# A change to a kernel

A Trainium2 kernel in raw Bass. Each change is traced through the code before it is run; then its result is given, and at the end why.

## The inputs

From the reference program:

~~~python
kernel_name = 'mk_adaln_d2_jaxref_r8_ace0a3'
~~~

The reference program's inputs, by name, type and shape:

~~~text
L0_attn_x: float32 [1, 1024, 512]
L0_attn_A_log: float32 [512, 16]
L0_attn_D: float32 [512]
L0_attn_x_proj_w: float32 [48, 512]
L0_attn_dt_proj_w: float32 [512, 16]
L0_attn_dt_proj_b: float32 [512]
L0_ffn_base_W: float32 [512, 512]
L0_ffn_base_b: float32 [512]
L0_ffn_router_W: float32 [15, 512]
L0_ffn_router_b: float32 [15]
L0_ffn_A: float32 [8, 16, 512]
L0_ffn_B: float32 [8, 512, 16]
L0_ffn_expert_map: int32 [15]
L0_c: float32 [1, 512]
L0_wmod: float32 [512, 3072]
L1_attn_w_attn: float32 [512, 1536]
L1_attn_b_attn: float32 [1536]
L1_attn_w_proj: float32 [512, 512]
L1_attn_b_proj: float32 [512]
L1_ffn_w_gate: float32 [1376, 512]
L1_ffn_w_up: float32 [1376, 512]
L1_ffn_w_down: float32 [512, 1376]
L1_c: float32 [1, 512]
L1_wmod: float32 [512, 3072]
~~~

## The kernel

This version passes the check below. Parts that the changes do not touch are left out, as marked.

~~~python
import math
from contextlib import ExitStack
import numpy as np
import concourse.bass as bass
from concourse import mybir
SQRT_HALF = 0.5 ** 0.5
P = 128
T, D = 1024, 512
NT, DC = T // P, D // P
HALF = 512
NS, RANK = 16, 16
E, R, NR = 8, 16, 15
NH, HD = 32, 16
GH = 4
NG = NH // GH
INTER = 1376
IC = (INTER + P - 1) // P
EPS = 1e-5
QK_ORDER = (0, 4, 1, 5, 2, 6, 3, 7)
QK_FIRST = 2
V_FIRST = 1
LEAD = 12
MAGIC = 12582912.0
LOW = -3e38
ATT_K = 96
ATT_R = 3
ATT_A = 24
ATT_S = ATT_K + ATT_A
ATT_ALL = ATT_S + ATT_R
PARTS_Q = (0, 0, 1, 1, 0, 2)
PARTS_K = (0, 1, 0, 1, 2, 0)
# ... lines 32 to 35 left out
ALU = mybir.AluOpType
ACT = mybir.ActivationFunctionType
AX = mybir.AxisListType.X
UNITS = (
# ... lines 40 to 49 left out
NU = len(UNITS)
FU = NU * GH
U_A = 3
SUNITS = tuple(u for i in range(NT) for u in
               [(None, i, kb) for kb in range(i // 4 * 4, i + 1)] + [(j, i, 0) for j in range(GH) if i >= 4])
SU = len(SUNITS)
assert SU == FU
S_ALL = NG * SU
S_PRO = SU + LEAD
T_AT = 4
S_RING, S_POS, T_POS = [], [], []
for n_ in range(S_ALL + 1):
    if (n_ % SU == T_AT and n_ > SU) or n_ == S_ALL:
        T_POS.append(len(S_RING))
        S_RING.append(("T", len(T_POS) - 1))
# ... lines 65 to 67 left out
C_BANK, B_BANK, DA_BANK = 4, 5, 6
def program(nc, a, out):
    ctx = ExitStack()
    with ctx:
        KB = 1024
        base = 16512
        def at(name, kb, shape, dt=F32, off=0):
            return nc.alloc_sbuf_tensor_at(name, shape, dt, offset=base + int(kb * KB) + off)
        x_tok = at("x_tok", 0, [P, NT, D])
        xn = at("xn", 16, [P, 2, D])
# ... lines 78 to 81 left out
        def tiny(name, shape, dt=F32):
            n = int(np.prod(shape[1:])) * (2 if dt == BF16 else 4)
            t = nc.alloc_sbuf_tensor_at(name, shape, dt, offset=base + small[0])
            small[0] += (n + 31) // 32 * 32
            assert small[0] <= 30 * KB
            return t
# ... lines 88 to 97 left out
        mv = tiny("mv", [P, NT, 2])
        veps = tiny("veps", [P, NT])
        rstd = tiny("rstd", [P, NT])
        mhalf = tiny("mhalf", [P, NT])
        nA = tiny("nA", [P, DC * NS])
        dtb = tiny("dtb", [P, DC])
        Dp = tiny("Dp", [P, DC])
        bqk = tiny("bqk", [P, 8])
        state = tiny("state", [P, DC * NS])
        wrk = at("wrk", 30, [P, 512])
        F_AT, H_AT, WP_AT, G_AT = 32, 80, 96, 104
        wmod = at("wmod", F_AT, [P, DC, 6 * D])
        wg = at("wg", F_AT, [P, DC, INTER])
        wu = at("wu", F_AT, [P, DC, INTER], off=DC * INTER * 4)
        OT = at("OT", F_AT + 43, [P, T])
        hT = at("hT", H_AT, [P, DC, T])
        AO = at("AO", H_AT, [P, NT, D])
        wproj = at("wproj", WP_AT, [P, DC, D])
        wbase = at("wbase", G_AT, [P, DC, D])
        war = at("war", G_AT + 8, [P, DC, E * R + NR])
        wlb = at("wlb", G_AT + 8, [P, D], off=2304)
        xpw = at("xpw", G_AT + 8, [P, DC, 64], off=2304 + 2048)
        dtw = at("dtw", G_AT + 8, [RANK, D], off=2304 + 2048 + 1024)
        wattn = at("wattn", G_AT + 16, [P, DC, 3 * D])
        dtT = at("dtT", G_AT + 40, [P, DC, T])
        uT = at("uT", G_AT + 56, [P, DC, T])
        RG = G_AT + 72
        sp_log = at("sp_log", RG, [P, DC, HALF])
        sp_exp = at("sp_exp", RG + 8, [P, DC, HALF])
        sp_w = at("sp_w", RG + 16, [P, DC, HALF])
        dBx = at("dBx", RG + 8, [P, DC, HALF])
        hs = at("hs", RG, [P, DC, HALF])
        hC = at("hC", RG + 16, [P, DC, HALF])
        C_sb = at("C_sb", RG + 24, [P, 2, HALF])
        dtin = at("dtin", RG + 24, [RANK, T])
        BCs = at("BCs", WP_AT + 4, [96, T], BF16)
        zb = at("zb", WP_AT + 6, [P, HALF], BF16)
        mid = at("mid", 16, [2 * NS, T], BF16)
        bcf = at("bcf", WP_AT, [2 * NS, T])
        lgt = at("lgt", RG, [P, NT, NR])
        prb = at("prb", RG + 1, [P, NT, NR])
        cmpg = at("cmpg", RG + 2, [P, NT, NR, NR])
        cmpe = at("cmpe", RG + 10, [P, NT, NR, NR])
        rank = at("rank", RG + 18, [P, NT, NR])
        wexp = at("wexp", RG + 19, [P, NT, E])
        lower = at("lower", RG + 20, [P, NR, NR])
        onehot = at("onehot", RG + 21, [P, E, NR])
        eidx = at("eidx", RG + 22, [P, E, NR])
        emapi = at("emapi", RG + 23, [P, NR], I32)
        emapf = at("emapf", RG + 23, [P, NR], F32, off=64)
        rb = at("rb", RG + 23, [P, NR], F32, off=128)
        rsum8 = at("rsum8", RG + 23, [P, 4, NT], F32, off=256)
        hw = at("hw", G_AT + 40, [P, NT, P])
        hwT = at("hwT", G_AT + 44, [P, T])
        yst = at("yst", G_AT + 48, [P, 2, D])
        bbc = at("bbc", G_AT + 52, [P, D])
        qkf = at("qkf", G_AT + 40, [P, 2, HALF])
        qkp = at("qkp", G_AT + 44, [P, 3, 3, HALF], BF16)
        vbc = at("vbc", 16, [P, D])
        V = at("V", G_AT + 70, [P, NT, NH, 32])
        prob = at("prob", G_AT, [P, 4, GH, HALF])
        stack = [at("stack0", G_AT + 54, [P, 2, GH, T], BF16), at("stack1", F_AT + 22, [P, 2, GH, T], BF16),
                 at("stack2", G_AT + 32, [P, 2, GH, T], BF16)]
        negm = at("negm", G_AT + 102, [P, P], BF16)
        mrow = at("mrow", 30, [P, NT, GH, NT])
        rr = at("rr", 31, [P, GH * NT])
        rd = at("rd", 31, [GH * NT, P], off=128)
        r3 = at("r3", G_AT + 53, [GH * NT, 3, P], BF16)
        rec = at("rec", 31, [P, 2, 4, GH], off=640)
        AOT = at("AOT", G_AT, [P, DC, T])
        bpc = at("bpc", 18, [P, D])
        f_e = at("f_e", G_AT, [P, 2, HALF])
        f_r = at("f_r", G_AT + 4, [P, 2, HALF])
        f_y = at("f_y", G_AT + 8, [P, 2, HALF])
        f_s = at("f_s", G_AT + 12, [P, 2, HALF])
        f_a = at("f_a", G_AT + 16, [P, 2, HALF])
        f_m = at("f_m", G_AT + 20, [P, 2, HALF])
        wd = at("wd", G_AT + 24, [P, IC, D])
        inter = at("inter", G_AT + 46, [P, IC, T], BF16)
        wdp = at("wdp", G_AT + 68, [P, 3, IC, D], BF16)
        ps = ctx.enter_context(nc.psum_tensor("ps", [P, 8, HALF], F32))
        parts_dram = nc.dram_tensor("parts_dram", (3, 2 * D, T), BF16, kind="Internal").ap()
        sems = {}
        def sem(name):
            if name not in sems:
                sems[name] = ctx.enter_context(nc.semaphore(name))
            return sems[name]
        for n in ("in_c in_x in_id in_misc in_l0 in_lf in_attn in_proj in_gate in_up in_down wd_p0 wd_p1 wd_p2 wd_r0 wd_r1 in_att "
                  "c_exp c_silu mod_acc mod_prod mod_mm mod_done mod_rest negA setup "
                  "ln_ve ln_rstd ln_norm ln_tr ln_hT "
                  "xp_mm xp_dt xp_bc dt_mm sp_e sp_w sp_act sp_lo sp_dve sp_free "
                  "b_mm c_mm c_evac da_done dbx_done scan_done st_done hc_done sum_done y_done ym yt "
                  "x0 ar_mm r_soft r_exp hw_done hw_tr hw_evac f0_mm f0_y x1 x1pre bias0 "
                  "qk_mm qk_evac qk_split v_mm v_done "
                  "s_mm m_done r_part rec_done r_rdy rt_mm rt_evac st_mm exp_done pv_done ot_evac ot_tr ao_done v_ones "
                  "aot_tr aot_evac pj_mm pj_y x2 x2pre bias1 "
                  "g_mm f_exp f_sgn f_y0 f_out dn_mm dn_y0 dn_sgn dn_y dn_done out_dma dchain pchain achain").split():
            sem(n)
        in_wm = [[sem(f"in_wm{l}{k}") for k in range(DC)] for l in range(2)]
        qk_wr = [sem(f"qk_wr{i}") for i in range(3)]
        stk = [sem(f"stk{i}") for i in range(3)]
        rrow = [sem(f"rrow{i}") for i in range(3)]
        S = sems
        block = ctx.enter_context(nc.Block())
        def half(h):
            return slice(h * HALF, (h + 1) * HALF)
        def tile(t):
            return slice(t * P, (t + 1) * P)
        def s_steps(t, k):
            return max(0, S_PRO * ((t - V_FIRST) * DC + k + 1) // ((NT - V_FIRST) * DC))
        def scan_turns(eng, body):
            for h in range(2):
                body(h, 0, h == 0, False)
                with eng.Fori(1, NS // 2 - 1) as m:
                    body(h, m, False, False)
                body(h, NS // 2 - 1, False, True)
        def M_of(i):
            return min(P, INTER - (i % IC) * P)
        @block.sync
        def _(sp):
            def load(dst, src, s):
                sp.dma_start(dst, src).then_inc(s, 16)
            load(cc[:], a["c"], S["in_c"])
# ... lines 221 to 246 left out
            def load_rows(s):
                for j in range(GH):
                    load(stack[s][ATT_K:ATT_S, 0, j, :].bitcast(U16), a["qconst"], S["in_att"])
                    load(stack[s][ATT_S:ATT_ALL, 1, j, :].bitcast(U16), a["kones"], S["in_att"])
# ... lines 251 to 255 left out
            def load_stack(g):
                for a_ in range(2):
                    pair = slice(2 * a_, 2 * a_ + 2)
                    for o, order in ((0, PARTS_Q), (1, PARTS_K)):
                        for b, part in enumerate(order):
                            at_ = o * D + (g * GH + a_ * 2) * HD
                            load(stack[g % 3][16 * b:16 * b + 16, o, pair, :],
                                 parts_dram[part, at_:at_ + 2 * HD, :].rearrange("(h d) t -> d h t", d=HD), stk[g % 3])
                    load(stack[g % 3][ATT_K:ATT_S, 1, pair, :].bitcast(U16),
                         a["alibi"][g * GH + 2 * a_:g * GH + 2 * a_ + 2, :, :].rearrange("h r t -> r h t"), stk[g % 3])
            for i in range(16):
# ... lines 267 to 273 left out
                for part in range(3):
                    sp.dma_start(parts_dram[part, ob * P:(ob + 1) * P, half(h)], qkp[:, i % 3, part, :]) \
                      .then_inc(qk_wr[i % 3], 16)
            for i in range(3):
                sp.wait_ge(qk_wr[i], 16 * 3 * len(range(i, 16, 3)))
            def load_shift(g):
                sp.wait_ge(S["rt_evac"], g + 1)
                for r in range(3):
                    load(stack[g % 3][ATT_S + r:ATT_S + r + 1, 0, :, :]
                         .rearrange("o h (i c) -> o (h i) c", c=P), r3[:, r, :], rrow[g % 3])
# ... lines 284 to 303 left out
        def _(pool):
            n = [0]
            def link(ins):
                n[0] += 1
                ins.then_inc(S["pchain"], 1)
                pool.wait_ge(S["pchain"], n[0])
            pool.memset(ones[:], 1.0).then_inc(S["setup"], 1)
            pool.memset(zb[:], 0.0).then_inc(S["setup"], 1)
            pool.memset(state[:], 0.0).then_inc(S["setup"], 1)
            link(pool.memset(mhalf[:], -0.5))
            def ln_rstd(l, h):
                pool.wait_ge(S["ln_ve"], 2 * l + h + 1)
                pool.tensor_tensor(rstd[:, 4 * h:4 * h + 4], veps[:, 4 * h:4 * h + 4], mhalf[:, 0:4], ALU.pow) \
                    .then_inc(S["ln_rstd"], 1)
            def pre_add(l, s, row):
                for t in range(NT):
                    pool.wait_ge(S["ln_norm"], NT * l + t + 1)
                    pool.tensor_tensor(x_tok[:, t, :], x_tok[:, t, :], row, ALU.add).then_inc(S[s], 1)
            ln_rstd(0, 0)
            ln_rstd(0, 1)
            for i in range(2 * DC):
                h, c = i // DC, i % DC
                if c == 0:
                    for c_ in range(DC):
                        pool.wait_ge(S["sp_e"], DC * h + c_ + 1)
                        pool.tensor_tensor(uT[:, c_, half(h)], sp_exp[:, c_, :], uT[:, c_, half(h)], ALU.subtract) \
                            .then_inc(S["sp_lo"], 1)
                pool.wait_ge(S["sp_dve"], i + 1)
                link(pool.tensor_tensor(dtT[:, c, half(h)], dtT[:, c, half(h)], sp_log[:, c, :], ALU.add))
                pool.tensor_tensor(uT[:, c, half(h)], dtT[:, c, half(h)], hT[:, c, half(h)], ALU.mult) \
                    .then_inc(S["sp_free"], 1)
            pool.wait_ge(S["sp_free"], 2 * DC)
            def scan(h, m, first_, last):
                for o in range(2):
                    N = m * 2 + (16 * h + o)
                    pool.wait_ge(S["c_evac"], N + 1)
                    for c in range(DC):
                        pool.wait_ge(S["scan_done"], N * DC + (c + 1))
                        if not (first_ and o == 0):
                            pool.wait_ge(S["sum_done"], N * DC + (c - 3))
                        pool.tensor_tensor(hC[:, c, :], hs[:, c, :], C_sb[:, o, :], ALU.mult) \
                            .then_inc(S["hc_done"], 1)
            scan_turns(pool, scan)
            ln_rstd(1, 0)
            ln_rstd(1, 1)
            pool.wait_ge(S["bias0"], 16 * 5 + 1)
            pre_add(1, "x1pre", bbc[:])
            pool.wait_ge(S["mod_prod"], 2)
            link(pool.tensor_tensor(wmod[:, 0, :], wmod[:, 0, :], wmod[:, 1, :], ALU.add))
            pool.wait_ge(S["mod_prod"], DC)
            link(pool.tensor_tensor(wmod[:, 2, :], wmod[:, 2, :], wmod[:, 3, :], ALU.add))
            pool.tensor_tensor(wmod[:, 0, :], wmod[:, 0, :], wmod[:, 2, :], ALU.add).then_inc(S["mod_acc"], 1)
            ln_rstd(2, 0)
            ln_rstd(2, 1)
            pool.wait_ge(S["x1"], NT)
            pool.memset(V[:, :, :, HD:32], 1.0).then_inc(S["v_ones"], 1)
            pool.wait_ge(S["bias1"], 16 * 2 + 1)
            pre_add(2, "x2pre", bpc[:])
            ln_rstd(3, 0)
            ln_rstd(3, 1)
            for i in range(IC + 1):
                for part, k in ((0, i), (1, i - 1)):
                    if 0 <= k < IC:
                        M = M_of(k)
                        pool.wait_ge(S[f"wd_p{part}"], k + 1)
                        pool.tensor_tensor(wd[0:M, k, :], wd[0:M, k, :], wdp[0:M, part, k, :], ALU.subtract) \
                            .then_inc(S[f"wd_r{part}"], 1)
        @block.scalar
        def _(act):
            n = [0]
            def link(ins):
                n[0] += 1
                ins.then_inc(S["achain"], 1)
                act.wait_ge(S["achain"], n[0])
            A_ = act.activation
            act.preload_act_table_set("natural_log_exp_and_others")
            act.wait_ge(S["in_c"], 16)
            A_(ce[:], cc[:], ACT.Exp, scale=-1.0).then_inc(S["c_exp"], 1)
            def ln_out(l, layer, jshift, jscale, halves=(0, 1)):
                for h in halves:
                    act.wait_ge(S["ln_tr"], NT * l + 4 * h + 4)
                    if h == 0:
                        act.wait_ge(S["mod_done"], layer + 1)
                    for c in range(DC):
                        A_(hT[:, c, half(h)], ps[:, 4 * h + c, :], ACT.Identity,
                           scale=modc[:, layer, jscale, c:c + 1], bias=modc[:, layer, jshift, c:c + 1]) \
                            .then_inc(S["ln_hT"], 1)
            act.wait_ge(S["in_misc"], 16 * 6)
            A_(nA[:], nA[:], ACT.Exp).then_inc(S["negA"], 1)
            ln_out(0, 0, 0, 1)
            for h in range(2):
                for c in range(DC):
                    i = DC * h + c
                    act.wait_ge(S["dt_mm"], i + 1)
                    if h:
                        act.wait_ge(S["sp_free"], c + 1)
                    link(A_(sp_log[:, c, :], ps[:, 4 * h + c, :], ACT.Abs, bias=dtb[:, c:c + 1]))
                    link(A_(sp_exp[:, c, :], sp_log[:, c, :], ACT.Exp, scale=-1.0))
                    A_(uT[:, c, half(h)], sp_exp[:, c, :], ACT.Square, scale=SQRT_HALF).then_inc(S["sp_e"], 1)
                for c in range(DC):
                    act.wait_ge(S["sp_w"], DC * h + c + 1)
                    A_(sp_log[:, c, :], sp_w[:, c, :], ACT.Ln).then_inc(S["sp_act"], 1)
            act.wait_ge(S["sp_free"], 2 * DC)
            act.wait_ge(S["negA"], 2)
            def scan(h, m, first_, last):
                for o in range(2):
                    N = m * 2 + (16 * h + o)
                    act.wait_ge(S["c_mm"], N + 1)
                    if not first_:
                        act.wait_ge(S["hc_done"], N * DC - 4)
                    A_(C_sb[:, o, :], ps[:, C_BANK, :], ACT.Copy).then_inc(S["c_evac"], 1)
                    for c in range(DC):
                        if not (first_ and o == 0 and c < 2):
                            act.wait_ge(S["scan_done"], N * DC + (c - 1))
                        A_(ps[:, DA_BANK + c % 2, :], dtT[:, c, half(h)], ACT.Exp,
                           scale=nA[:, bass.ds(m * 2 + (o + c * NS), 1)]).then_inc(S["da_done"], 1)
            scan_turns(act, scan)
            ln_out(1, 0, 3, 4)
            for k in range(DC):
                act.wait_ge(in_wm[1][k], 16)
                A_(wmod[:, k, :], wmod[:, k, :], ACT.Identity, scale=sc[:, 1, k:k + 1]).then_inc(S["mod_prod"], 1)
            act.wait_ge(S["r_soft"], 1)
            A_(prb[:], lgt[:], ACT.Exp).then_inc(S["r_exp"], 1)
            for b in range(2):
                act.wait_ge(S["hw_tr"], 4 * b + 4)
                A_(hwT[:, half(b)], ps[:, b, :], ACT.Copy).then_inc(S["hw_evac"], 1)
            ln_out(2, 1, 0, 1, (0,))
            for i in range(16):
                if i == QK_FIRST:
                    ln_out(2, 1, 0, 1, (1,))
                act.wait_ge(S["qk_mm"], i + 1)
                if i >= 2:
                    act.wait_ge(S["qk_split"], i - 1)
                ob = QK_ORDER[i % 8]
                A_(qkf[:, i % 2, :], ps[:, i % 4, :], ACT.Identity, bias=bqk[:, ob:ob + 1],
                   scale=1.0 / HD if ob < DC else 1.0).then_inc(S["qk_evac"], 1)
            def evacuate(g, b):
                act.wait_ge(S["pv_done"], g * NU + (U_A + 1 if b == 0 else NU))
                if g:
                    act.wait_ge(S["ot_tr"], 2 * (g - 1) + b + 1)
                A_(OT[:, half(b)], ps[:, 6 + b, :], ACT.Copy).then_inc(S["ot_evac"], 1)
            for F in range(NG * FU):
                g, f = F // FU, F % FU
                u, j = F // GH, F % GH
                act.wait_ge(S["st_mm"], F + 1)
                if j == 0 and u >= 4:
                    act.wait_ge(S["pv_done"], u - 3)
                A_(prob[:, u % 4, j, :], ps[:, 3 + F % 3, :], ACT.Exp).then_inc(S["exp_done"], 1)
                if g and f == 4:
                    evacuate(g - 1, 1)
                if f == 20:
                    evacuate(g, 0)
            evacuate(NG - 1, 1)
            for h in range(2):
                act.wait_ge(S["aot_tr"], 4 * h + 4)
                for c in range(DC):
                    A_(AOT[:, c, half(h)], ps[:, 4 * h + c, :], ACT.Copy).then_inc(S["aot_evac"], 1)
            ln_out(3, 1, 3, 4, (0,))
            for i in range(2 * IC):
# ... lines 463 to 465 left out
                M = min(P, INTER - ib * P)
                for part in range(3):
                    k = i - part
                    if 0 <= k < IC:
                        if part == 0 and k == 0:
                            act.wait_ge(S["in_down"], 32)
                        if part:
                            act.wait_ge(S[f"wd_r{part - 1}"], k + 1)
                        A_(wdp[0:M_of(k), part, k, :], wd[0:M_of(k), k, :], ACT.Copy).then_inc(S[f"wd_p{part}"], 1)
                act.wait_ge(S["g_mm"], i + 1)
                if i >= 2:
                    act.wait_ge(S["f_y0"], i - 1)
                link(A_(f_e[0:M, s, :], ps[0:M, 2 * s, :], ACT.Exp, scale=-1.0))
                link(A_(f_e[0:M, s, :], f_e[0:M, s, :], ACT.Ln, bias=1.0))
                A_(f_e[0:M, s, :], f_e[0:M, s, :], ACT.Exp, scale=-1.0).then_inc(S["f_exp"], 1)
                act.wait_ge(S["f_y0"], i + 1)
                if i >= 2:
                    act.wait_ge(S["f_out"], i - 1)
                A_(f_s[0:M, s, :], f_y[0:M, s, :], ACT.Sign).then_inc(S["f_sgn"], 1)
            for t in range(NT):
                act.wait_ge(S["dn_y0"], t + 1)
                if t >= 2:
                    act.wait_ge(S["dn_y"], t - 1)
                A_(f_s[:, t % 2, :], f_y[:, t % 2, :], ACT.Sign).then_inc(S["dn_sgn"], 1)
        @block.tensor
        def _(pe):
            mm = pe.matmul
            def ln_transpose(l, h):
                for t in range(4 * h, 4 * h + 4):
                    pe.wait_ge(S["ln_norm"], NT * l + t + 1)
                    for c in range(DC):
                        ins = pe.transpose(ps[:, 4 * h + c, (t % 4) * P:(t % 4 + 1) * P],
                                           xn[:, t % 2, c * P:(c + 1) * P], identf[:])
                    ins.then_inc(S["ln_tr"], 1)
            def modulations(layer, cols, rows, bank):
                pe.wait_ge(S["mod_acc"], layer + 1)
                for j in cols:
                    for c in range(DC):
                        ins = mm(ps[:, bank, j * DC + c:j * DC + c + 1], wmod[:, 0, j * D + c * P:j * D + (c + 1) * P],
                           ones[:, 0:1], start=True, stop=True)
                for r, j in enumerate(rows):
                    ins = mm(ps[:, bank + 1 + r, :], ones[:], wmod[:, 0, j * D:(j + 1) * D], start=True, stop=True)
                ins.then_inc(S["mod_mm"], 1)
            pe.wait_ge(S["in_id"], 16)
            pe.wait_ge(S["setup"], 3)
            ln_transpose(0, 0)
            modulations(0, (0, 1), (), 6)
            pe.wait_ge(S["mod_done"], 1)
            ln_transpose(0, 1)
            pe.wait_ge(S["in_l0"], 32)
            for h in range(2):
                pe.wait_ge(S["ln_hT"], 4 * h + 4)
                for k in range(DC):
                    ins = mm(ps[0:64, 4 * h, :], xpw[:, k, :], hT[:, k, half(h)], start=(k == 0), stop=(k == DC - 1))
                ins.then_inc(S["xp_mm"], 1)
                pe.wait_ge(S["xp_dt"], h + 1)
                for c in range(DC):
                    mm(ps[:, 4 * h + c, :], dtw[:, c * P:(c + 1) * P], dtin[:, half(h)], start=True, stop=True) \
                        .then_inc(S["dt_mm"], 1)
            pe.wait_ge(S["sp_dve"], 2)
            pe.wait_ge(S["sp_e"], 2)
            modulations(0, (2, 3, 4), (5,), 0)
            def broadcast(h, n, guarded):
                if guarded:
                    pe.wait_ge(S["dbx_done"], n * DC + 16 * h * DC)
                mm(ps[:, B_BANK, :], sel[:, bass.ds(n, 1)].to_broadcast([96, P]), BCs[:, half(h)],
                   start=True, stop=True).then_inc(S["b_mm"], 1)
                if guarded:
                    pe.wait_ge(S["c_evac"], n + 16 * h)
                mm(ps[:, C_BANK, :], sel[:, bass.ds(n + NS, 1)].to_broadcast([96, P]), BCs[:, half(h)],
                   start=True, stop=True).then_inc(S["c_mm"], 1)
            def scan(h, m, first_, last):
                if isinstance(m, int) and m == 0:
                    if h == 0:
                        pe.wait_ge(S["in_misc"], 16 * 6)
                        pe.wait_ge(S["xp_bc"], 2)
                        pe.wait_ge(S["sp_dve"], 2 * DC)
                        pe.wait_ge(S["sp_act"], 2 * DC)
                        pe.wait_ge(S["mod_rest"], 1)
                    else:
                        pe.wait_ge(S["x0"], 4)
                    for c in range(DC):
                        mm(ps[:, c, :], zb[:, 0:P], zb[:], start=True, stop=False, skip_group_check=True)
                    broadcast(h, 0, h > 0)
                for o in range(2):
                    N = m * 2 + (16 * h + o)
                    for c in range(DC):
                        if c == 1 and not (last and o == 1):
                            broadcast(h, m * 2 + (1 + o), True)
                        pe.wait_ge(S["hc_done"], N * DC + (c + 1))
                        mm(ps[:, c, :], identf[:], hC[:, c, :], start=False, stop=False,
                           skip_group_check=True).then_inc(S["sum_done"], 1)
                if last:
                    for c in range(DC):
                        ins = mm(ps[:, c, :], zb[:, 0:P], zb[:], start=False, stop=True, skip_group_check=True)
                    ins.then_inc(S["y_done"], 1)
                    pe.wait_ge(S["ym"], 4 * h + 4)
                    for t in range(4):
                        for c in range(DC):
                            ins = pe.transpose(ps[:, t, c * P:(c + 1) * P],
                                               dtT[:, c, (4 * h + t) * P:(4 * h + t + 1) * P], identf[:])
                        ins.then_inc(S["yt"], 1)
            scan_turns(pe, scan)
            pe.wait_ge(S["x0"], NT)
# ... lines 570 to 578 left out
            def base_out(t):
                for k in range(DC):
                    mm(ps[:, 4 + t % 4, :], hT[:, k, tile(t)], wbase[:, k, :], start=(k == 0), stop=False)
            def lora_out(t):
                mm(ps[:, 4 + t % 4, :], hwT[:, tile(t)], wlb[:], start=False, stop=True).then_inc(S["f0_mm"], 1)
            for t in range(4):
                base_out(t)
# ... lines 586 to 600 left out
            for i in range(16):
# ... lines 602 to 608 left out
                for k in range(DC):
                    ins = mm(ps[:, i % 4, :], wattn[:, k, ob * P:(ob + 1) * P], hT[:, k, half(h)],
                             start=(k == 0), stop=(k == DC - 1))
                ins.then_inc(S["qk_mm"], 1)
            def ring_free(pos):
                if pos >= 3:
                    what, k = S_RING[pos - 3]
                    if what == "S":
                        pe.wait_ge(S["m_done"], k + 1)
                    else:
                        pe.wait_ge(S["rt_evac"], k + 1)
            def shift_transpose(g):
                ring_free(T_POS[g])
                pe.wait_ge(S["r_rdy"], g + 1)
                pe.transpose(ps[0:GH * NT, T_POS[g] % 3, 0:P], rr[:], identf[:]).then_inc(S["rt_mm"], 1)
            def scores(n):
                g, (j, i, kb) = n // SU, SUNITS[n % SU]
                if n % SU == T_AT and g:
                    shift_transpose(g - 1)
                if n % SU == 0:
# ... lines 629 to 634 left out
                if j is None:
                    for j_ in range(GH):
                        ins = mm(ps[:, bank, tile(j_)], qk[0:ATT_S, 0, j_, tile(i)], qk[0:ATT_S, 1, j_, tile(kb)],
                                 start=True, stop=kb < i)
                        if kb == i:
                            ins = mm(ps[:, bank, tile(j_)], negm[:], identb[:], start=False, stop=True)
                else:
                    ins = mm(ps[:, bank, :], qk[0:ATT_S, 0, j, tile(i)], qk[0:ATT_S, 1, j, 0:HALF], start=True, stop=True)
                ins.then_inc(S["s_mm"], 1)
            def transposed_scores(F):
# ... lines 645 to 651 left out
                for kb, q0, w, col in UNITS[u]:
                    diag = q0 == kb * P
                    ins = mm(ps[:, bank, col:col + w], qk[0:ATT_ALL, 1, j, tile(kb)], qk[0:ATT_ALL, 0, j, q0:q0 + w],
                             start=True, stop=not diag)
                    if diag:
                        ins = mm(ps[:, bank, col:col + P], identb[:], negm[:], start=False, stop=True)
                ins.then_inc(S["st_mm"], 1)
            def weighted_values(U, piece):
                g, u = U // NU, U % NU
                if piece == 0:
                    if u == 0 and g:
                        pe.wait_ge(S["ao_done"], 2 * g - 1)
                    if u == 2 and g:
                        pe.wait_ge(S["ao_done"], 2 * g)
                    pe.wait_ge(S["exp_done"], GH * (U + 1))
                kb, q0, w, col = UNITS[u][piece]
                b = q0 // HALF
                for j in range(GH):
                    ins = mm(ps[32 * j:32 * j + 32, 6 + b, q0 % HALF:q0 % HALF + w],
                             V[:, kb, g * GH + j, :], prob[:, U % 4, j, col:col + w],
                             start=(kb == 0), stop=(u == NU - 1 or (u == U_A and b == 0)), skip_group_check=True)
                if piece == len(UNITS[u]) - 1:
                    ins.then_inc(S["pv_done"], 1)
            def back(g, b):
                pe.wait_ge(S["ot_evac"], 2 * g + b + 1)
                for t in range(4):
                    ins = pe.transpose(ps[:, 6 + b, tile(t)], OT[:, (4 * b + t) * P:(4 * b + t + 1) * P], identf[:])
                ins.then_inc(S["ot_tr"], 1)
# ... lines 680 to 695 left out
            for F in range(NG * FU):
# ... lines 697 to 702 left out
                transposed_scores(F)
                if U >= 0 and 0 <= j - 2 < len(UNITS[U % NU]):
                    weighted_values(U, j - 2)
                if g and f == 8:
                    back(g - 1, 1)
                if f == 24:
# ... lines 709 to 720 left out
            for t in range(NT):
                pe.wait_ge(S["aot_evac"], 4 if t < 4 else 8)
                for k in range(DC):
                    ins = mm(ps[:, t, :], AOT[:, k, tile(t)], wproj[:, k, :], start=(k == 0), stop=(k == DC - 1))
# ... lines 725 to 729 left out
            for i in range(2 * IC):
# ... lines 731 to 734 left out
                M = M_of(i)
# ... lines 736 to 738 left out
                for b, w in ((0, wg), (1, wu)):
                    for k in range(DC):
                        ins = mm(ps[0:M, 2 * s + b, :], w[:, k, ib * P:ib * P + M], hT[:, k, half(h)],
                                 start=(k == 0), stop=(k == DC - 1))
                ins.then_inc(S["g_mm"], 1)
            pe.wait_ge(S["wd_p2"], IC)
            for t in range(NT):
# ... lines 746 to 748 left out
                for k in range(IC):
                    M = M_of(k)
                    for part in range(3):
                        ins = mm(ps[:, 4 + t % 4, :], inter[0:M, k, tile(t)], wdp[0:M, part, k, :],
                                 start=(k == 0 and part == 0), stop=(k == IC - 1 and part == 2))
                ins.then_inc(S["dn_mm"], 1)
        @block.vector
        def _(v):
            n = [0]
            def link(ins):
                n[0] += 1
                ins.then_inc(S["dchain"], 1)
                v.wait_ge(S["dchain"], n[0])
            ts, tt, stt = v.tensor_scalar, v.tensor_tensor, v.scalar_tensor_tensor
            def ln_stats(tiles):
                for t in tiles:
                    v.bn_stats(stats[:, t, :], x_tok[:, t, :]).then_inc(S["dchain"], 1)
                    n[0] += 1
            def ln_var(h):
                v.wait_ge(S["dchain"], n[0])
                for t in range(4 * h, 4 * h + 4):
                    v.bn_aggr(mv[:, t, :], stats[:, t, :]).then_inc(S["dchain"], 1)
                    n[0] += 1
                v.wait_ge(S["dchain"], n[0])
                ts(veps[:, 4 * h:4 * h + 4], mv[:, 4 * h:4 * h + 4, 1], EPS, None, ALU.add).then_inc(S["ln_ve"], 1)
            def ln_norm(l, h):
                v.wait_ge(S["ln_rstd"], 2 * l + h + 1)
                for t in range(4 * h, 4 * h + 4):
                    if not (l == 0 and t < 2):
                        v.wait_ge(S["ln_tr"], NT * l + t - 1)
                    ts(xn[:, t % 2, :], x_tok[:, t, :], mv[:, t, 0:1], rstd[:, t:t + 1], ALU.subtract, ALU.mult) \
                        .then_inc(S["ln_norm"], 1)
            def mod_sum(layer):
                v.wait_ge(in_wm[layer][0], 16)
                link(ts(wmod[:, 0, :], wmod[:, 0, :], sc[:, layer, 0:1], None, ALU.mult))
                for k in range(1, DC):
                    v.wait_ge(in_wm[layer][k], 16)
                    ins = stt(wmod[:, 0, :], wmod[:, k, :], sc[:, layer, k:k + 1], wmod[:, 0, :], ALU.mult, ALU.add)
                    if k < DC - 1:
                        link(ins)
                ins.then_inc(S["mod_acc"], 1)
            def gate(dst, src, tmp):
                link(ts(tmp, src, 0.0, 2.0, ALU.is_ge, ALU.mult))
                link(stt(dst, tmp, 1.0, src, ALU.subtract, ALU.mult))
                link(ts(dst, dst, 0.25, None, ALU.max))
                link(stt(dst, tmp, 1.0, dst, ALU.subtract, ALU.mult))
# ... lines 795 to 810 left out
            for h in range(2):
                v.wait_ge(S["xp_mm"], h + 1)
                link(v.tensor_copy(dtin[:, half(h)], ps[0:RANK, 4 * h, :]))
                v.tensor_copy(bcf[:, half(h)], ps[32:64, 4 * h, :]).then_inc(S["xp_dt"], 1)
            v.wait_ge(S["negA"], 1)
            v.wait_ge(S["in_misc"], 16 * 6)
            link(ts(bqk[:, 0:4], bqk[:, 0:4], 1.0 / HD, None, ALU.mult))
            ts(nA[:], nA[:], -1.0, None, ALU.mult).then_inc(S["negA"], 1)
            def split_bc(h):
                b, m_ = bcf[:, half(h)], mid[:, half(h)]
                v.wait_ge(S["xp_dt"], h + 1)
                link(v.tensor_copy(BCs[0:32, half(h)], b))
                link(tt(b, b, BCs[0:32, half(h)], ALU.subtract))
                link(v.tensor_copy(m_, b))
                link(v.tensor_copy(BCs[32:64, half(h)], m_))
                link(tt(b, b, m_, ALU.subtract))
                v.tensor_copy(BCs[64:96, half(h)], b).then_inc(S["xp_bc"], 1)
            for h in range(2):
                for c in range(DC):
                    v.wait_ge(S["sp_e"], DC * h + c + 1)
                    ts(sp_w[:, c, :], sp_exp[:, c, :], 1.0, None, ALU.add).then_inc(S["sp_w"], 1)
                split_bc(h)
                for c in range(DC):
                    ts(dtT[:, c, half(h)], ps[:, 4 * h + c, :], dtb[:, c:c + 1], 0.0, ALU.add, ALU.max)
                    v.wait_ge(S["sp_act"], DC * h + c + 1)
                    link(stt(sp_w[:, c, :], sp_w[:, c, :], 1.0, sp_exp[:, c, :], ALU.subtract, ALU.subtract))
                    link(tt(sp_log[:, c, :], sp_log[:, c, :], sp_w[:, c, :], ALU.subtract))
                    v.wait_ge(S["sp_lo"], DC * h + c + 1)
                    link(tt(sp_log[:, c, :], sp_log[:, c, :], uT[:, c, half(h)], ALU.max))
                    tt(sp_log[:, c, :], sp_log[:, c, :], sp_exp[:, c, :], ALU.min).then_inc(S["sp_dve"], 1)
            v.wait_ge(S["mod_mm"], 2)
            link(v.tensor_copy(modc[:, 0, 2:5, :], ps[:, 0, 8:20].rearrange("p (j c) -> p j c", c=DC)))
            gate(gb0[:], ps[:, 1, :], wrk[:])
            link(v.tensor_copy(modt[:, 0, :], modc[:, 0, 2, :]))
            gate(modc[:, 0, 2, :], modt[:, 0, :], modt[:, 1, :])
            ts(modc[:, 0, 4, :], modc[:, 0, 4, :], 1.0, None, ALU.add).then_inc(S["mod_rest"], 1)
            v.wait_ge(S["sp_free"], 2 * DC)
            v.wait_ge(S["setup"], 3)
            def scan(h, m, first_, last):
                def driven(o, c):
                    N = m * 2 + (16 * h + o)
                    v.wait_ge(S["b_mm"], N + 1)
                    if not (first_ and o == 0):
                        v.wait_ge(S["scan_done"], N * DC + (c - 3))
                    tt(dBx[:, c, :], uT[:, c, half(h)], ps[:, B_BANK, :], ALU.mult).then_inc(S["dbx_done"], 1)
                def keep_state(o, c):
                    v.wait_ge(S["scan_done"], m * 2 * DC + ((16 * h + o) * DC + c + 1))
                    v.tensor_copy(state[:, bass.ds(m * 2 + (o + c * NS), 1)], hs[:, c, HALF - 1:HALF]) \
                        .then_inc(S["st_done"], 1)
                if isinstance(m, int) and m == 0:
                    driven(0, 0)
                before = None
                for o in range(2):
                    N = m * 2 + (16 * h + o)
                    for c in range(DC):
                        if not (last and o == 1 and c == DC - 1):
                            driven(o + (c + 1) // DC, (c + 1) % DC)
                        v.wait_ge(S["da_done"], N * DC + (c + 1))
                        v.wait_ge(S["dbx_done"], N * DC + (c + 1))
                        if not (first_ and o == 0):
                            v.wait_ge(S["hc_done"], N * DC + (c - 3))
                        init = 0.0 if h == 0 else state[:, bass.ds(m * 2 + (o + c * NS), 1)]
                        v.tensor_tensor_scan(hs[:, c, :], ps[:, DA_BANK + c % 2, :], dBx[:, c, :], init,
                                             ALU.mult, ALU.add).then_inc(S["scan_done"], 1)
                        if before and h == 0:
                            keep_state(*before)
                        before = (o, c)
                if h == 0:
                    keep_state(*before)
                if last:
                    v.wait_ge(S["y_done"], h + 1)
                    for c in range(DC):
                        link(stt(dtT[:, c, half(h)], hT[:, c, half(h)], Dp[:, c:c + 1], ps[:, c, :], ALU.mult, ALU.add))
                        ts(dtT[:, c, half(h)], dtT[:, c, half(h)], modc[:, 0, 2, c:c + 1], None, ALU.mult) \
                            .then_inc(S["ym"], 1)
                    for t in range(4):
                        v.wait_ge(S["yt"], 4 * h + t + 1)
                        tt(x_tok[:, 4 * h + t, :], x_tok[:, 4 * h + t, :], ps[:, t, :], ALU.add).then_inc(S["x0"], 1)
                    for t in range(4 * h, 4 * h + 4):
                        v.wait_ge(S["x0"], t + 1)
                        ln_stats((t,))
                    ln_var(h)
                    if h == 0:
                        v.wait_ge(S["st_done"], DC * NS)
            scan_turns(v, scan)
            v.wait_ge(S["x0"], NT)
            ln_norm(1, 0)
            ln_norm(1, 1)
            v.wait_ge(S["bias0"], 16 * 5)
            tt(bbc[:], bbc[:], gb0[:], ALU.mult).then_inc(S["bias0"], 1)
            link(v.tensor_copy(emapf[:], emapi[:]))
            link(tt(onehot[:], eidx[:], emapf[:].unsqueeze(1).to_broadcast([P, E, NR]), ALU.is_equal))
            for b in range(4):
                v.wait_ge(S["ar_mm"], 2 * b + 2)
# ... lines 905 to 943 left out
            def gated(mmsem, ysem, xsem, presem, bank, g, halfway=None):
                for t in range(NT + 2):
                    if t == NT // 2 and halfway:
                        halfway()
                    if t < NT:
# ... lines 949 to 962 left out
            def layer1_mods():
                v.wait_ge(S["mod_mm"], 3)
                pm = ps[:, 1, 0:24].rearrange("p (j c) -> p j c", c=DC)
                link(v.tensor_copy(modc[:, 1, 0:2, :], pm[:, 0:2, :]))
                link(v.tensor_copy(modc[:, 1, 3:5, :], pm[:, 3:5, :]))
                gate(ga1[:], ps[:, 2, :], wrk[:])
                gate(gb1[:], ps[:, 3, :], wrk[:])
                link(ts(modc[:, 1, 1, :], modc[:, 1, 1, :], 1.0, None, ALU.add))
                link(ts(modc[:, 1, 4, :], modc[:, 1, 4, :], 1.0, 1.0 / 128.0, ALU.add, ALU.mult))
                ts(modc[:, 1, 3, :], modc[:, 1, 3, :], 1.0 / 128.0, None, ALU.mult).then_inc(S["mod_done"], 1)
# ... lines 973 to 987 left out
            def value(t):
                v.wait_ge(S["v_mm"], t + 1)
                tt(V[:, t, :, 0:HD], ps[:, 4 + t % 4, :].rearrange("p (h d) -> p h d", d=HD),
                   vbc[:].rearrange("p (h d) -> p h d", d=HD), ALU.add).then_inc(S["v_done"], 1)
            def maximum(n):
                j, i, kb = SUNITS[n % SU]
                bank = S_POS[n] % 3
                if n % SU == 0 and n:
                    v.wait_ge(S["r_rdy"], n // SU)
                v.wait_ge(S["s_mm"], n + 1)
                if j is None:
                    v.reduce_max(mrow[:, kb, :, i], ps[:, bank, :].rearrange("p (j c) -> p j c", c=P), AX) \
                        .then_inc(S["m_done"], 1)
                else:
                    v.reduce_max(mrow[:, 0, j, i:i + 1], ps[:, bank, :], AX).then_inc(S["m_done"], 1)
                g = n // SU
                if n % SU == SU - 1:
                    v.wait_ge(S["m_done"], n + 1)
                    if g:
                        v.wait_ge(S["rt_mm"], g)
                    v.tensor_reduce(rr[:], mrow[:].rearrange("p k j i -> p (j i) k"), AX, ALU.max, negate=True) \
                        .then_inc(S["r_rdy"], 1)
                if g and n % SU == T_AT - 1:
                    split_shift(g - 1)
            def split_shift(g):
                v.wait_ge(S["rt_mm"], g + 1)
                if g:
                    v.wait_ge(rrow[(g - 1) % 3], 16 * 3 * ((g - 1) // 3 + 1))
                pr = ps[0:GH * NT, T_POS[g] % 3, 0:P]
                v.tensor_copy(r3[:, 0, :], pr).then_inc(S["r_part"], 1)
                v.wait_ge(S["r_part"], g * 3 + 1)
                tt(rd[:], pr, r3[:, 0, :], ALU.subtract).then_inc(S["r_part"], 1)
                v.wait_ge(S["r_part"], g * 3 + 2)
                v.tensor_copy(r3[:, 1, :], rd[:]).then_inc(S["r_part"], 1)
                v.wait_ge(S["r_part"], g * 3 + 3)
                tt(r3[:, 2, :], rd[:], r3[:, 1, :], ALU.subtract).then_inc(S["rt_evac"], 1)
            def normalise(g, b):
                v.wait_ge(S["ot_tr"], g * 2 + (b + 1))
                o = ps[:, 6 + b, :].rearrange("p (t j d) -> p t j d", t=4, d=32)
                v.reciprocal(rec[:, b, :, :], o[:, :, :, HD]).then_inc(S["rec_done"], 1)
                v.wait_ge(S["rec_done"], g * 2 + (b + 1))
                tt(AO[:, 4 * b:4 * b + 4, g * (GH * HD):(g + 1) * (GH * HD)].rearrange("p t (j d) -> p t j d", d=HD),
                   o[:, :, :, 0:HD], rec[:, b, :, :].unsqueeze(3).to_broadcast([P, 4, GH, HD]), ALU.mult) \
                    .then_inc(S["ao_done"], 1)
# ... lines 1032 to 1044 left out
            for F in range(NG * FU):
# ... lines 1046 to 1048 left out
                if F + S_PRO == S_ALL + T_AT:
                    split_shift(NG - 1)
                if g and f == 11:
                    normalise(g - 1, 1)
                if f == 27:
# ... lines 1054 to 1058 left out
            def trunc(y, s, M, sgn_sem, sgn_count, dst):
                link(ts(f_a[0:M, s, :].bitcast(I32), y.bitcast(I32), 0x7FFFFFFF, None, ALU.bitwise_and))
                link(ts(f_m[0:M, s, :], f_a[0:M, s, :], MAGIC, None, ALU.add))
                link(stt(f_a[0:M, s, :], f_m[0:M, s, :], MAGIC, f_a[0:M, s, :], ALU.subtract, ALU.subtract))
                link(stt(f_m[0:M, s, :], f_a[0:M, s, :], 0.0, f_m[0:M, s, :], ALU.is_gt, ALU.subtract))
                v.wait_ge(sgn_sem, sgn_count)
                return stt(dst, f_m[0:M, s, :], MAGIC, f_s[0:M, s, :], ALU.add, ALU.mult)
            for i in range(2 * IC):
                h, ib, s = i // IC, i % IC, i % 2
                M = M_of(i)
# ... lines 1069 to 1074 left out
                v.wait_ge(S["f_y0"], i + 1)
                trunc(f_y[0:M, s, :], s, M, S["f_sgn"], i + 1, inter[0:M, ib, half(h)]).then_inc(S["f_out"], 1)
            for t in range(NT):
                s = t % 2
# ... lines 1079 to 1086 left out
def bf16_bits(x):
    b = np.ascontiguousarray(x, dtype=np.float32).view(np.uint32)
    return ((b + 0x7FFF + ((b >> 16) & 1)) >> 16).astype(np.uint16)
def bf16_value(b):
    return (b.astype(np.uint32) << 16).view(np.float32)
def alibi_slopes():
    cp2 = 2 ** math.floor(math.log2(NH))
    b = 2 ** (-2 ** (-(math.log2(cp2) - 3)))
    return (b ** np.arange(1, cp2 + 1, dtype=np.float32)).astype(np.float32)
def constants():
    def three(x):
        h = bf16_bits(x)
        m = bf16_bits(x - bf16_value(h))
        return h, m, bf16_bits(x - bf16_value(h) - bf16_value(m))
# ... lines 1101 to 1109 left out
    return {
        "ident": np.eye(P, dtype=np.float32), "identb": bf16_bits(np.eye(P)),
        "sel": bf16_bits(np.tile(np.eye(2 * NS), (3, 1))),
        "negm": bf16_bits(np.where(p[:, None] > p[None, :], -1e38, 0.0)),
        "qconst": bf16_bits(qconst), "kones": bf16_bits(np.ones((ATT_R, T))), "alibi": alibi,
        "lower": np.tile(np.tril(np.ones((NR, NR), np.float32), -1)[None], (P, 1, 1)),
        "eidx": np.tile(np.arange(E, dtype=np.float32)[None, :, None], (P, 1, NR)),
    }
def kernel(**inp):
# ... lines 1119 to 1128 left out
    arrays = dict(
# ... lines 1130 to 1133 left out
        D=cols(g["L0_attn_D"]), dt_b=cols(g["L0_attn_dt_proj_b"]),
# ... lines 1135 to 1145 left out
    aps = {k: nc.dram_tensor(f"in_{k}", x.shape, mybir.dt.from_np(x.dtype), kind="ExternalInput").ap()
           for k, x in arrays.items()}
    out = nc.dram_tensor("out_x", (T, D), F32, kind="ExternalOutput").ap()
# ... lines 1149 to 1152 left out
~~~

## The check

Each version is built for the chip and then run in the instruction-level simulator with its race detector on. The run must end, and the outputs must be finite and agree with the reference within bounds. A version can fail by a data race, a semaphore race, a deadlock, NaN or inf, wrong values, a read of memory that it has not written, or a refusal by the build. The simulator fills memory that was never written with NaN and refuses most reads of bytes that still belong to an earlier tile.

## Change 1, to the kernel above

~~~diff
--- before.py
+++ after.py
@@ -126,6 +126,8 @@
         sp_exp = at("sp_exp", RG + 8, [P, DC, HALF])
         sp_w = at("sp_w", RG + 16, [P, DC, HALF])
         dBx = at("dBx", RG + 8, [P, DC, HALF])
+        dB3 = [dBx[:, DC - 1, :], at("dB3", RG + 28, [P, HALF])[:]]
+        B_sb = at("B_sb", 30, [P, HALF])
         hs = at("hs", RG, [P, DC, HALF])
         hC = at("hC", RG + 16, [P, DC, HALF])
         C_sb = at("C_sb", RG + 24, [P, 2, HALF])
@@ -186,7 +188,7 @@
                   "c_exp c_silu mod_acc mod_prod mod_mm mod_done mod_rest negA setup "
                   "ln_ve ln_rstd ln_norm ln_tr ln_hT "
                   "xp_mm xp_dt xp_bc dt_mm sp_e sp_w sp_act sp_lo sp_dve sp_free "
-                  "b_mm c_mm c_evac da_done dbx_done scan_done st_done hc_done sum_done y_done ym yt "
+                  "b_mm c_mm c_evac b_evac da_done dbx_done dbx3_done scan_done st_done hc_done sum_done y_done ym yt "
                   "x0 ar_mm r_soft r_exp hw_done hw_tr hw_evac f0_mm f0_y x1 x1pre bias0 "
                   "qk_mm qk_evac qk_split v_mm v_done "
                   "s_mm m_done r_part rec_done r_rdy rt_mm rt_evac st_mm exp_done pv_done ot_evac ot_tr ao_done v_ones "
@@ -333,7 +335,14 @@
                 pool.tensor_tensor(uT[:, c, half(h)], dtT[:, c, half(h)], hT[:, c, half(h)], ALU.mult) \
                     .then_inc(S["sp_free"], 1)
             pool.wait_ge(S["sp_free"], 2 * DC)
+            def driven(h, N, o):
+                pool.wait_ge(S["b_evac"], N + 1)
+                pool.tensor_tensor(dB3[o], uT[:, DC - 1, half(h)], B_sb[:], ALU.mult).then_inc(S["dbx3_done"], 1)
             def scan(h, m, first_, last):
+                if isinstance(m, int) and m == 0:
+                    if h:
+                        pool.wait_ge(S["scan_done"], 16 * DC)
+                    driven(h, 16 * h, 0)
                 for o in range(2):
                     N = m * 2 + (16 * h + o)
                     pool.wait_ge(S["c_evac"], N + 1)
@@ -343,6 +352,8 @@
                             pool.wait_ge(S["sum_done"], N * DC + (c - 3))
                         pool.tensor_tensor(hC[:, c, :], hs[:, c, :], C_sb[:, o, :], ALU.mult) \
                             .then_inc(S["hc_done"], 1)
+                        if c == 1 and not (last and o == 1):
+                            driven(h, N + 1, 1 - o)
             scan_turns(pool, scan)
             ln_rstd(1, 0)
             ln_rstd(1, 1)
@@ -405,7 +416,14 @@
                     A_(sp_log[:, c, :], sp_w[:, c, :], ACT.Ln).then_inc(S["sp_act"], 1)
             act.wait_ge(S["sp_free"], 2 * DC)
             act.wait_ge(S["negA"], 2)
+            def copy_b(N, read):
+                act.wait_ge(S["b_mm"], N + 1)
+                if read:
+                    act.wait_ge(S["dbx3_done"], N)
+                A_(B_sb[:], ps[:, B_BANK, :], ACT.Copy).then_inc(S["b_evac"], 1)
             def scan(h, m, first_, last):
+                if isinstance(m, int) and m == 0:
+                    copy_b(16 * h, h > 0)
                 for o in range(2):
                     N = m * 2 + (16 * h + o)
                     act.wait_ge(S["c_mm"], N + 1)
@@ -417,6 +435,8 @@
                             act.wait_ge(S["scan_done"], N * DC + (c - 1))
                         A_(ps[:, DA_BANK + c % 2, :], dtT[:, c, half(h)], ACT.Exp,
                            scale=nA[:, bass.ds(m * 2 + (o + c * NS), 1)]).then_inc(S["da_done"], 1)
+                        if c == 2 and not (last and o == 1):
+                            copy_b(N + 1, True)
             scan_turns(act, scan)
             ln_out(1, 0, 3, 4)
             for k in range(DC):
@@ -527,7 +547,8 @@
             modulations(0, (2, 3, 4), (5,), 0)
             def broadcast(h, n, guarded):
                 if guarded:
-                    pe.wait_ge(S["dbx_done"], n * DC + 16 * h * DC)
+                    pe.wait_ge(S["dbx_done"], n * (DC - 1) + 16 * h * (DC - 1))
+                    pe.wait_ge(S["b_evac"], n + 16 * h)
                 mm(ps[:, B_BANK, :], sel[:, bass.ds(n, 1)].to_broadcast([96, P]), BCs[:, half(h)],
                    start=True, stop=True).then_inc(S["b_mm"], 1)
                 if guarded:
@@ -863,14 +884,20 @@
                 for o in range(2):
                     N = m * 2 + (16 * h + o)
                     for c in range(DC):
-                        if not (last and o == 1 and c == DC - 1):
-                            driven(o + (c + 1) // DC, (c + 1) % DC)
+                        if c < DC - 2:
+                            driven(o, c + 1)
+                        elif c == DC - 1 and not (last and o == 1):
+                            driven(o + 1, 0)
                         v.wait_ge(S["da_done"], N * DC + (c + 1))
-                        v.wait_ge(S["dbx_done"], N * DC + (c + 1))
+                        if c < DC - 1:
+                            v.wait_ge(S["dbx_done"], N * (DC - 1) + (c + 1))
+                        else:
+                            v.wait_ge(S["dbx3_done"], N + 1)
                         if not (first_ and o == 0):
                             v.wait_ge(S["hc_done"], N * DC + (c - 3))
                         init = 0.0 if h == 0 else state[:, bass.ds(m * 2 + (o + c * NS), 1)]
-                        v.tensor_tensor_scan(hs[:, c, :], ps[:, DA_BANK + c % 2, :], dBx[:, c, :], init,
+                        v.tensor_tensor_scan(hs[:, c, :], ps[:, DA_BANK + c % 2, :],
+                                             dBx[:, c, :] if c < DC - 1 else dB3[o], init,
                                              ALU.mult, ALU.add).then_inc(S["scan_done"], 1)
                         if before and h == 0:
                             keep_state(*before)
~~~

### Trace

1. Hunks in order.
- Allocation: adds `dB3 = [dBx[:, 3, :], tile at RG+28 KB]` and `B_sb` at 30 KB, both [128, 512] fp32.
- Semaphores: adds `b_evac`, `dbx3_done`.
- Pool: new `driven` writes `dB3[o]` from `uT[:, 3]` and `B_sb`, at m == 0 and after c == 1.
- Act: new `copy_b` copies `ps[:, B_BANK]` (bank 5) into `B_sb`, at m == 0 and after c == 2.
- PE: `broadcast` waits `dbx_done >= 3n + 48h` and `b_evac >= n + 16h`.
- Vector: `driven` only for c = 0, 1, 2; scan c = 3 waits `dbx3_done` and reads `dB3[o]`.

2. Space. RG = 104 + 72 = 176. `dB3` covers KB 204 to 206: 16512 + 206·1024 = 227456 bytes. `negm` at G_AT+102 = 206 KB already ends at 227712, above it. `C_sb` covers RG+24 to RG+28, so `dB3` starts where `C_sb` and `dtin` end. `V` (174 to 206 KB) overlaps, but its memset waits `x1 >= NT`, after the scan.

3. `B_sb` shares bytes with `wrk` (30 KB). Is the first copy ordered after `gate(gb0[:], ps[:, 1, :], wrk[:])`? Every gate op is linked, then `mod_rest` is incremented. PE waits `mod_rest >= 1` before `broadcast(0, 0)`, and `copy_b(0)` waits `b_mm >= 1`. That chain closes it. `layer1_mods` reuses `wrk` after vector's last scan, which waits `dbx3_done >= 32`. Lines 795 to 810 are left out, but they precede `mod_rest` on vector.

4. Operands. Pool reads `uT` and `B_sb` and writes `dB3`, all SBUF, as GpSimd requires. Act reads PSUM and writes SBUF fp32, which is legal. `uT[:, 3]` was written by pool and is covered by `sp_free >= 8`. `B_sb` is written by `copy_b(N)` before `driven` passes `b_evac >= N+1`.

5. Counts. Vector now increments `dbx_done` three times per state. N = 0 gives 1, 2, 3, N = 17 gives 52 to 54, N = 31 gives 94 to 96. Scan (N, c) waits 3N + c + 1, which matches. PE for state n' waits 3n': 3 for n' = 1, 48 for `broadcast(1, 0)`, 93 for n' = 31. The vector wait `scan_done >= 4N + c − 3` is unchanged and still names scan (N−1, c). `b_evac` and `dbx3_done` each get one increment per state. h = 0 gives 0 at the start, then N+1 up to 15, with the last one skipped. h = 1 starts at 16 and ends at 31, so each total is 32.

6. Overwrite of bank 5. Broadcast n' waits for all three vector reads (3n') and the act copy of n'−1 (`b_evac >= n'`). Both readers of the previous value are waited for.

7. Overwrite of `dB3`. Pool `driven(N+1)` writes `dB3[1−o]`, last read by scan (N−1, 3). Pool has passed `scan_done >= 4N + 2`, which includes that scan. At h = 1, `scan_done >= 64` covers it. `dB3[0]` aliases `sp_exp[:, 3]`, whose readers end before `sp_free = 8`. `B_sb` overwrite: `copy_b(N+1)` waits `dbx3_done >= N+1`, which is pool's read for state N.

8. Is there a cycle? `copy_b(N+1)` sits after da(N, 2) and needs broadcast N+1. PE issues that at c == 1 of N, after `hc_done >= 4N+1`, `dbx_done >= 3N+3` and `b_evac >= N+1`. Vector's `driven(N, 2)` precedes scan (N, 1), needs only da(N, 0) and scan (N, 0), and `copy_b(N)` is earlier on act. Pool `driven(N+1)` after hc(N, 1) needs `copy_b(N+1)`, hence da(N, 2), which waits `scan_done >= 4N+1`. The C half of the broadcast waits `c_evac >= N+1`, done at the start of N on act. Scan (N, 3) needs da(N, 3), issued after `copy_b(N+1)`, and `hc_done >= 4N`, both reachable. At h = 1, `copy_b(16)` waits for PE's `x0 >= 4`, and vector reaches that without act. No cycle appears on first, middle or last trips.

9. Two readers of bank 5. Before the change only vector read `ps[:, B_BANK, :]`. Now act reads it too:
- act: `wait_ge(b_mm, N+1)`, then `A_(B_sb[:], ps[:, B_BANK, :], ACT.Copy)`
- vector: `wait_ge(b_mm, N+1)`, then `tt(dBx[:, c, :], uT[...], ps[:, B_BANK, :], ALU.mult)`

Does anything order them? For N = 0, `copy_b(0, False)` waits only `b_mm >= 1`. `driven(0, 0)` has first_ and o == 0, so it also waits only `b_mm >= 1`. Both are released by the same increment and read all 128 partitions of the same bank. Vector never waits on `b_evac`, and act never waits on `dbx_done`.

10. Middle trip, N = 6. `copy_b(6)` follows da(5, 2) and waits `b_mm >= 7` and `dbx3_done >= 6`. Vector's `driven(6, 0)` sits before scan (5, 3) and waits `b_mm >= 7` and `scan_done >= 21`. Neither wait comes from the other engine's read. Later, `driven(6, 1)` follows scan (5, 3), which waited da(5, 3), an act instruction behind the copy in a strict FIFO queue. That gives at most an indirect order for c = 1 and 2. The c = 0 read stays unordered. At N = 16, both again follow `b_mm >= 17`, with `dbx3_done >= 16` and `scan_done >= 61` long met.

11. Is read against read a fault? The Trainium skill page "PSUM — Partial Sum Buffer" states that two different engines on one bank × quadrant at once raise `PSUM_COLLISION`. A ScalarE read against a VectorE read is included, and colliding readers mostly get wrong data. The two accesses of step 9 are therefore a bank conflict with nothing ordering them, first at N = 0.

12. Remaining places. Act writes banks 6 and 7 as before, guarded by `scan_done`. Bank 4 is still read by act alone. Each new semaphore has a single incrementing engine, so no wait can be met by two sources.

13. Weighing. Counts, buffer reuse and liveness all close, and the arithmetic is unchanged apart from the engine that forms the c = 3 product. The one open item is the unordered act and vector reads of bank 5. They lack an ordering on every schedule, and they are met at the first state, right after `broadcast(0, 0)`. The Trainium skill does not say whether the simulator's race detector counts two reads as a conflict. If it did not, the version would pass, since step 6 closes the write side. The forecast is a PSUM bank conflict on bank 5, reported as a data race.

Verdict before the run: it fails with a data race (chance of passing: 35 in 100).

### Result

The version failed with a data race.

~~~text
PsumBankConflict: PSUM bank conflict (core 0): Activation READ(ps) and the earlier DVE READ(ps) both use PSUM bank 5, partitions 0-31, and nothing orders them: the earlier instruction is DVE instruction #114 and engine Activation is only synchronized with DVE instructions through #112.
Prior Instruction I-6876 : DVE TensorTensor wait:S[b_mm]>=1 out=[dt.float32@dBx_92_set+512:[[2048, 128], [1, 512]]] in=[dt.float32@uT_88_set+1024:[[4096, 128], [1, 512]], dt.float32@ps_set+2560:[[4096, 128], [1, 512]]] op=AluOpType.mult  update:S[dbx_done]++1
Current Instruction I-1072 : ACT Activation wait:S[b_mm]>=1 out=[dt.float32@B_sb_94_set:[[512, 128], [1, 512]]] in=[dt.float32@ps_set+2560:[[4096, 128], [1, 512]], 0, 1, 0] func=ActivationFunctionType.Copy  update:S[b_evac]++1
  Fil
~~~

## Trying a fix

Steps 9 to 11 found this. DVE TensorTensor I-6876, instruction #114, is `driven(0, 0)`; Activation I-1072 is `copy_b(0, False)`. Both wait only `b_mm` >= 1 on bank 5. Vector's read for each state must wait for that state's `b_evac`.

~~~diff
--- before.py
+++ after.py
@@ -872,4 +872,5 @@
                     N = m * 2 + (16 * h + o)
                     v.wait_ge(S["b_mm"], N + 1)
+                    v.wait_ge(S["b_evac"], N + 1)
                     if not (first_ and o == 0):
                         v.wait_ge(S["scan_done"], N * DC + (c - 3))
~~~

`b_evac` >= N + 1 places all three vector reads after the copy; `broadcast` keeps the next copy behind them through `dbx_done`. The new risk is a cycle. `copy_b(N + 1)` needs da(N, 2), broadcast N + 1 and pool's product N, hence only vector work before `driven(N + 1, 0)`. At N = 16 the copy follows `x0` >= 4. Counts and space stay unchanged, so a second hidden fault is the main doubt. Chance of passing: 90 in 100.

The patched version passed the check.

The run confirms that waiting `b_evac` before VectorE's reads closes the fault without a cycle in the simulator; the patched version was not run on a chip. It cures the fault. The kept `b_mm` wait is implied by `b_evac`. It gives up only the overlap of copy and reads. The first cause's "is `driven(0, 0)`" is false: `dBx_92_set+512` belongs to `driven(0, 1)`. The printed code shows no other place to mend.

## Why change 1 failed

The rule comes from the Trainium skill page "PSUM — Partial Sum Buffer": two engines must not use one bank × quadrant at once, reads against reads included. In the original scan only VectorE read bank 5, and PE's `dbx_done` wait kept the next write away. A chip could be harmed where the two reads overlap: that page reports `PSUM_COLLISION` and mostly wrong data for colliding readers (not run here).

The trace in hindsight. The trace's forecast was right. Steps 9 and 11 decided it. Step 8 leaves out waits in "needs only da(N, 0) and scan (N, 0)": `driven(N, 2)` itself waits `b_mm >= N + 1` and `scan_done >= 4N − 1`, and the scan (N, 0) ahead of it also waits `dbx_done >= 3N + 1` and `hc_done >= 4N − 3`. In the patched version each `driven` waits `b_evac >= N + 1` too, which `copy_b(N)` meets without waiting for those reads. Step 10's partial order reaches c = 2 at N = 0 as well, but c = 1 there precedes scan (0, 0). Step 2 is right about `V`: [P, 8, 32, 32] in fp32 takes 8 · 32 · 32 · 4 bytes = 32 KB per partition, so it covers 174 to 206 KB and overlaps `dB3`. The printed tile `wdp` (172 to 205 KB) overlaps it too, and the printed code writes it only in the feed-forward loop, after the scan. Steps 2 and 3 leaned on left-out lines for `x1` and the `layer1_mods` call. The result settles step 13's doubt: the detector flags two reads.

To carry over. When a change adds an access to a PSUM bank from another engine, check that a chain of waits orders it, before or after, against every access that a different engine makes to the same bank and 32-partition quadrant, reads included. A shared wait on the producing matmul releases both readers together and orders neither.
